# A change to a kernel

A Trainium2 kernel in raw Bass. Each change is traced through the code before it is run; then its result is given, and at the end why.

## The inputs

From the reference program:

~~~python
kernel_name = 'mk_adaln_d1_jaxref_r8_563a82'
_drawn_inputs = setup_inputs
def setup_inputs(seed: int=0):
    np.random.seed(seed)
    _w = jnp.asarray
    def _L0_attn_setup():
        import jax, jax.numpy as jnp
        import numpy as np
        D_HEAD = 64
        MASK_FILL = -1000000.0
        key = jax.random.key(seed)
        ks = jax.random.split(key, 5)
        batch, seq, d_model, n_heads, d_head = (4, 256, 128, 16, D_HEAD)
        bound_qkv = float(np.sqrt(6.0 / (d_model + n_heads * d_head)))
        bound_out = float(np.sqrt(6.0 / (d_head + n_heads * d_model)))
        return {'resid': jax.random.normal(ks[0], (batch, seq, d_model), dtype=jnp.float32), 'W_Q': jax.random.uniform(ks[1], (d_model, n_heads, d_head), jnp.float32, -bound_qkv, bound_qkv), 'W_K': jax.random.uniform(ks[2], (d_model, n_heads, d_head), jnp.float32, -bound_qkv, bound_qkv), 'W_V': jax.random.uniform(ks[3], (d_model, n_heads, d_head), jnp.float32, -bound_qkv, bound_qkv), 'W_out': jax.random.uniform(ks[4], (d_head, n_heads, d_model), jnp.float32, -bound_out, bound_out), 'b_out': jnp.zeros((d_model,), dtype=jnp.float32)}
    _L0_attn_in = _L0_attn_setup()
    def _L0_ffn_setup():
        import jax, jax.numpy as jnp
        import numpy as np
        from jax import lax
        D = 128
        H = 512
        E = 8
        TOPK = 2
        key = jax.random.key(seed)
        ks = jax.random.split(key, 7)
        s = 0.02
        return {'x': jax.random.normal(ks[0], (2, 256, D), dtype=jnp.float32), 'W1': jax.random.normal(ks[1], (E, D, H), dtype=jnp.float32) * s, 'b1': jnp.zeros((E, H), dtype=jnp.float32), 'W2': jax.random.normal(ks[2], (E, H, D), dtype=jnp.float32) * s, 'b2': jnp.zeros((E, D), dtype=jnp.float32), 'Wr': jax.random.normal(ks[3], (D, E), dtype=jnp.float32) * s, 'br': jnp.zeros((E,), dtype=jnp.float32)}
    _L0_ffn_in = _L0_ffn_setup()
    _L0_c = _w((lambda *s: np.random.randn(*s).astype(np.float32) * 0.05)(16, 128))
    _L0_wmod = _w((lambda *s: np.random.randn(*s).astype(np.float32) * 0.05)(128, 6 * 128) * 128 ** (-0.5))
    _d = {'L0_attn_resid': _L0_attn_in['resid'], 'L0_attn_W_Q': _L0_attn_in['W_Q'], 'L0_attn_W_K': _L0_attn_in['W_K'], 'L0_attn_W_V': _L0_attn_in['W_V'], 'L0_attn_W_out': _L0_attn_in['W_out'], 'L0_attn_b_out': _L0_attn_in['b_out'], 'L0_ffn_W1': _L0_ffn_in['W1'], 'L0_ffn_b1': _L0_ffn_in['b1'], 'L0_ffn_W2': _L0_ffn_in['W2'], 'L0_ffn_b2': _L0_ffn_in['b2'], 'L0_ffn_Wr': _L0_ffn_in['Wr'], 'L0_ffn_br': _L0_ffn_in['br'], 'L0_c': _L0_c, 'L0_wmod': _L0_wmod}
    _x0 = _d['L0_attn_resid']
    _d['L0_attn_resid'] = jax.random.normal(jax.random.fold_in(jax.random.key(seed), 1), (16, 512, 128), dtype=_x0.dtype)
    del _x0
    return _d
def setup_inputs(seed=0):
    import zlib
    import numpy as np
    out = dict(_drawn_inputs(seed))
    spreads = {'L0_attn_b_out': (0.0, 0.338),
     'L0_ffn_b1': (0.0, 0.8),
     'L0_ffn_b2': (0.0, 0.487),
     'L0_ffn_br': (0.0, 0.46)}
    factors = {'L0_attn_W_Q': 8.0,
     'L0_attn_W_K': 8.0,
     'L0_attn_W_V': 4.134,
     'L0_attn_W_out': 4.081,
     'L0_ffn_W1': 5.97,
     'L0_ffn_W2': 5.39,
     'L0_ffn_Wr': 3.655}
    for name, (base, spread) in spreads.items():
        noise = np.random.default_rng([zlib.crc32(name.encode()), seed]).standard_normal(out[name].shape)
        drawn = base * np.exp(spread * noise) if base else spread * noise
        out[name] = jnp.asarray(drawn.astype(out[name].dtype))
    for name, factor in factors.items():
        out[name] = (out[name] * factor).astype(out[name].dtype)
    return out
~~~

## The kernel

This version passes the check below. Parts that the changes do not touch are left out, as marked.

~~~python
from contextlib import ExitStack
import concourse.bass as bass
from concourse import mybir
F32 = mybir.dt.float32
F32R = mybir.dt.float32r
ALU = mybir.AluOpType
ACT = mybir.ActivationFunctionType
AX = mybir.AxisListType
ds = bass.ds
P = 128
EPS = 1e-5
NEG = -1e30
# ... lines 13 to 22 left out
def adaln_moe_kernel(nc, resid, W_Q, W_K, W_V, W_out, b_out, W1, b1, W2, b2, Wr, br, c_in, wmod, out):
    B, S, D = resid.shape
    NH, DH = W_Q.shape[1], W_Q.shape[2]
    E, _, H = W1.shape
    NT = S // P
    NP = NH // 2
    HC = H // P
# ... lines 30 to 33 left out
    with ExitStack() as ctx:
        def sb(name, shape, dt=F32, at=ctx):
            return at.enter_context(nc.sbuf_tensor(name, shape, dt))
        def sem(name):
            return ctx.enter_context(nc.semaphore(name))
        banks = ctx.enter_context(nc.psum_tensor("banks", [P, 8, 512], F32))
# ... lines 40 to 43 left out
        x_all = sb("x_all", [P, B * NT, D])
        ident = sb("ident", [P, P])
        mod_cols = sb("mod_cols", [P, 6, B])
        gate_a = sb("gate_a", [P, B, D])
        gate_b = sb("gate_b", [P, B, D])
        neg_half = sb("neg_half", [P, NT])
        b1_cols = sb("b1_cols", [P, E * HC])
        b2_rows = sb("b2_rows", [E, D])
        wr_sb = sb("wr_sb", [D, E])
        br_b = sb("br_b", [P, E])
        stats = sb("stats", [P, NT, 6])
        meanvar = sb("meanvar", [P, NT, 2])
        var_eps = sb("var_eps", [P, NT])
        rstd = sb("rstd", [P, NT])
        xn = sb("xn", [P, NT, D])
        hf = sb("hf", [P, S])
        def pair(per, b, p):
            return per * NP * b + per * p
        def wait_alone(engine, semaphore, count):
            engine.wait_ge(semaphore, count)
            engine.nop(nofuse=True)
# ... lines 65 to 78 left out
        with ExitStack() as pa:
# ... lines 80 to 100 left out
            with ExitStack() as ps:
# ... lines 102 to 130 left out
                with nc.Block() as block:
                    @block.sync
                    def _(sp):
                        sp.dma_start(c_rows, c_in).then_inc(load_rows, 16)
                        sp.dma_start(b1_rows, b1.rearrange("e (c p) -> (e c) p", p=P)).then_inc(load_rows, 16)
                        sp.dma_start(wmod_sb, wmod).then_inc(load_mod, 16)
                        for dst, src in zip(raw_w, (W_Q, W_K, W_V)):
                            sp.dma_start(dst, src.rearrange("d h c -> d (h c)")).then_inc(load_w, 16)
                        sp.dma_start(x_all[:, 0:NT, :], resid[0].rearrange("(t p) d -> p t d", p=P)).then_inc(x_in, 16)
                        sp.wait_ge(gates_ok, 1)
                        sp.dma_start(gates_dram, g_out).then_inc(gates_out, 16)
                        sp.wait_ge(gates_out, 16)
                        gv = gates_dram.rearrange("b (g d) -> g b d", g=2)
                        for g, dst in enumerate((gate_a, gate_b)):
                            sp.dma_start(dst[:, :, :], gv[g].partition_broadcast(P)).then_inc(gates_in, 16)
                        sp.wait_ge(gates_in, 32)
                    @block.gpsimd
                    def _(pool):
                        pool.memset(ident[:, :], 0.0).then_inc(pool_zero, 1)
                        pool.memset(mask_w[:, :], 0.0).then_inc(pool_zero, 1)
                        pool.memset(neg_half[:, :], -0.5).then_inc(pool_const, 1)
                        pool.wait_ge(pool_zero, 2)
                        pool.affine_select(out=ident[:, :], in_=ident[:, :], compare_op=ALU.not_equal, fill=1.0,
                                           base=0, pattern=[[-1, P]], channel_multiplier=1).then_inc(pool_const, 1)
                        pool.affine_select(out=mask_w[:, 384:512], in_=mask_w[:, 384:512], compare_op=ALU.is_ge,
                                           fill=NEG, base=0, pattern=[[-1, P]], channel_multiplier=1)\
                            .then_inc(pool_const, 1)
                        pool.dma_start(bo_b[:, :], b_out.partition_broadcast(P)).then_inc(load_kept, 16)
                        pool.dma_start(br_b[:, :], br.partition_broadcast(P)).then_inc(load_kept, 16)
                        pool.dma_start(b2_rows[:, :], b2).then_inc(load_kept, 16)
                        pool.dma_start(wr_sb[:, :], Wr).then_inc(load_kept, 16)
                        wo_v = W_out.rearrange("c (n two) d -> two c n d", two=2)
                        for half in range(2):
                            pool.dma_start(wo[half * DH:(half + 1) * DH, :, :], wo_v[half]).then_inc(load_kept, 16)
                        pool.wait_ge(load_kept, 96)
                    @block.tensor
                    def _(pe):
                        pe.wait_ge(pool_const, 3)
                        pe.wait_ge(load_rows, 32)
                        pe.transpose(g_bank[:, 0:B], c_rows, ident[0:B, 0:B])
                        pe.transpose(g_bank[:, B:B + E * HC], b1_rows, ident[0:E * HC, 0:E * HC]).then_inc(cols_ps, 1)
                        pe.wait_ge(silu_ok, 1)
                        pe.wait_ge(load_mod, 16)
                        for j in range(6):
                            pe.matmul(s_banks[0][:, j * B:(j + 1) * B], wmod_sb[:, j * D:(j + 1) * D], silu_c,
                                      start=True, stop=True)
                        for g, j in enumerate((2, 5)):
                            mm = pe.matmul(s_banks[1][0:B, g * D:(g + 1) * D], silu_c, wmod_sb[:, j * D:(j + 1) * D],
                                           start=True, stop=True)
                        mm.then_inc(mod_ps, 1)
                    @block.scalar
                    def _(act):
                        act.wait_ge(cols_ok, 2)
                        act.activation(e_c, c_cols, ACT.Exp, scale=-1.0).then_inc(exp_c, 1)
                    @block.vector
                    def _(dve):
                        done = [0]
                        def link(ins):
                            done[0] += 1
                            ins.then_inc(dve_chain, 1)
                            dve.wait_ge(dve_chain, done[0])
                        dve.wait_ge(cols_ps, 1)
                        dve.tensor_copy(c_cols, g_bank[:, 0:B]).then_inc(cols_ok, 1)
                        dve.tensor_copy(b1_cols[:, :], g_bank[:, B:B + E * HC]).then_inc(cols_ok, 1)
# ... lines 195 to 197 left out
                        dve.tensor_tensor(silu_c, c_cols, sig_c, ALU.mult).then_inc(silu_ok, 1)
# ... lines 199 to 206 left out
                        dve.scalar_tensor_tensor(out=g_out, in0=g_mag, scalar=GATE_MIN, in1=g_sign,
                                                 op0=ALU.max, op1=ALU.mult).then_inc(gates_ok, 1)
# ... lines 209 to 244 left out
            with nc.Block() as block:
                @block.sync
                def _(sp):
                    def dup(b, p):
                        for h in range(2):
                            src, dst = (0, DH) if h == 0 else (DH, 0)
                            sp.wait_ge(k_hi, pair(2, b, p) + h + 1)
                            sp.dma_start(k_hi2[dst:dst + DH, p % 2, h, :].bitcast(F32),
                                         k_hi2[src:src + DH, p % 2, h, :].bitcast(F32)).then_inc(k_dup[p % 2], 16)
                    def body(b, first, last):
                        if first:
                            dup(0, 0)
                        for p in range(NP):
                            if p == 0 and not last:
                                sp.wait_ge(x_in, 16 * b + 16)
                                sp.dma_start(x_all[:, ds((b + 1) * NT, NT), :],
                                             resid[ds(b + 1, 1)].rearrange("b (t p) d -> p (b t) d", p=P))\
                                    .then_inc(x_in, 16)
                            if not (last and p == NP - 1):
                                dup(*after(b, p))
                    batches(sp, body)
                @block.gpsimd
                def _(pool):
                    def inv_std(b):
                        wait_alone(pool, ln_mv, NT * b + NT)
                        pool.tensor_scalar(var_eps[:, :], meanvar[:, :, 1], EPS, 1.0, ALU.add, ALU.mult)\
                            .then_inc(ln_eps, 1)
                        pool.wait_ge(ln_eps, b + 1)
                        pool.tensor_tensor(rstd[:, :], var_eps[:, :], neg_half[:, :], ALU.pow).then_inc(ln_rstd, 1)
                    inv_std(0)
                    def body(b, first, last):
                        for p in range(NP):
                            if p == 5 and not last:
                                inv_std(b + 1)
                            for h in range(2):
                                wait_alone(pool, rden, pair(2, b, p) + h + 1)
                                for r in ROW_ORDER:
                                    at, n = ROW_AT[r], (r + 1) * P
                                    part = probs[:, p % 2, h, at:at + n]
                                    pool.tensor_scalar(part, part, rdenom[:, p % 2, 4 * h + r:4 * h + r + 1], 1.0,
                                                       ALU.mult, ALU.mult)\
                                        .then_inc(p_norm, 1)
                    batches(pool, body)
                @block.tensor
                def _(pe):
# ... lines 290 to 303 left out
                    def h_transposes(b):
                        pe.wait_ge(ln_xn, NT * b + NT)
                        for t in range(NT):
                            mm = pe.transpose(q_bank[:, t * P:(t + 1) * P], xn[:, t, :], ident[:, :])
                        mm.then_inc(lnT_ps, 1)
                    def scores(b, p, h, u, begin):
# ... lines 310 to 315 left out
                        for r in UNITS[u]:
# ... lines 317 to 321 left out
                            mm = pe.matmul(ps, q, k_rest[:, p % 2, h, 0:n], start=False, stop=True)
                        mm.then_inc(s_ps, 1)
# ... lines 324 to 328 left out
                    def transposes(b, p, u, begin):
# ... lines 330 to 344 left out
                        for h, c, r, at in T_UNITS[u]:
                            src = ROW_AT[r] + c * P
                            mm = pe.transpose(bank[:, at:at + P], probs[:, p % 2, h, src:src + P], ident[:, :])
                        mm.then_inc(t_ps, 1)
                    def weigh_values(b, p):
# ... lines 350 to 354 left out
                        for c in range(NT):
                            for h in range(2):
                                n = S - c * P
                                hc = (2 * p + h) * DH
                                mm = pe.matmul(g_bank[h * DH:(h + 1) * DH, c * P:S], v_sb[:, c, hc:hc + DH],
                                               probs_T[:, h, KEY_AT[c]:KEY_AT[c] + n], start=(c == 0), stop=(c == NT - 1))
                        mm.then_inc(z_ps, 1)
# ... lines 362 to 369 left out
                    def project_out(b, t, k_taken):
# ... lines 371 to 373 left out
                        for p in range(NP):
                            mm = pe.matmul(k_bank[:, t * P:(t + 1) * P], z_T[:, p, t * P:(t + 1) * P], wo[:, p, :],
                                           start=(p == 0), stop=(p == NP - 1))
                        if t == NT - 1:
                            mm.then_inc(o_ps, 1)
                    def body(b, first, last):
                        if first:
                            h_transposes(0)
                            project(0, 0, None)
                        for p in range(NP):
                            begin = first and p == 0
                            prev, prev2 = before(b, p), two_before(b, p)
                            scores(b, p, 0, 0, begin)
                            if not (last and p == NP - 1):
# ... lines 388 to 391 left out
                                if p == 3 and not first:
# ... lines 393 to 396 left out
                            if not (first and p < 2):
                                weigh_values(*prev2)
                            out_tiles = list(range(NT)) if p == 2 and not first else []
                            if not begin:
                                transposes(*prev, 0, first and p == 1)
                                transposes(*prev, 1, first and p == 1)
# ... lines 403 to 407 left out
                            if p == 6 and not last:
# ... lines 409 to 422 left out
                    end = B - 1
# ... lines 424 to 430 left out
                @block.scalar
                def _(act):
                    def h_evac(b):
                        act.wait_ge(lnT_ps, b + 1)
                        if not isinstance(b, int) or b > 0:
                            act.wait_ge(h_rest, b)
                        act.activation(hf[:, :], q_bank, ACT.Identity, bias=mod_cols[:, 0, ds(b, 1)],
                                       scale=mod_cols[:, 1, ds(b, 1)]).then_inc(h_full, 1)
# ... lines 439 to 452 left out
                    def exponentials(b, p, h, rows):
                        for r in rows:
                            i = 4 * h + ROW_ORDER.index(r)
# ... lines 456 to 458 left out
                            act.activation(part, part, ACT.Exp, bias=neg_max[:, p % 2, col:col + 1], scale=-1.0,
                                           accum_out=denom[:, p % 2, col:col + 1]).then_inc(p_exp, 1)
                    h_evac(0)
                    round_qk(0, 0, False)
                    def body(b, first, last):
                        for p in range(NP):
                            begin = first and p == 0
                            prev = before(b, p)
                            if not (last and p == NP - 1):
                                round_qk(*after(b, p), not begin)
                            exponentials(b, p, 0, ROW_ORDER)
                            if not begin:
                                evac_T(*prev, 1, first and p == 1)
# ... lines 472 to 476 left out
                            if p == 6 and not last:
                                h_evac(b + 1)
# ... lines 479 to 483 left out
                    evac_T(B - 1, NP - 1, 1, False)
                    evac_T(B - 1, NP - 1, 3, False)
                @block.vector
                def _(dve):
                    def ln_stats(b):
                        dve.wait_ge(x_in, 16 * b + 16)
                        for t in range(NT):
                            dve.bn_stats(stats[:, t, :], x_all[:, ds(b * NT + t, 1), :].rearrange("p a d -> p (a d)"))\
                                .then_inc(ln_stat, 1)
                        for t in range(NT):
                            wait_alone(dve, ln_stat, NT * b + t + 1)
                            dve.bn_aggr(meanvar[:, t, :], stats[:, t, :]).then_inc(ln_mv, 1)
                    def ln_apply(b):
# ... lines 497 to 499 left out
                        for t in range(NT):
                            dve.tensor_scalar(xn[:, t, :], x_all[:, ds(b * NT + t, 1), :].rearrange("p a d -> p (a d)"),
                                              meanvar[:, t, 0:1], rstd[:, t:t + 1], ALU.subtract, ALU.mult)\
                                .then_inc(ln_xn, 1)
                    def split_h(b):
                        dve.wait_ge(h_full, b + 1)
                        if not isinstance(b, int) or b > 0:
                            dve.wait_ge(qk_ps, pair(2, b, 0))
                        dve.tensor_copy(h_hi[:, :], hf[:, :]).then_inc(h_rounded, 1)
                        dve.wait_ge(h_rounded, b + 1)
                        dve.tensor_tensor(h_lo[:, :], hf[:, :], h_hi[:, :].bitcast(F32), ALU.subtract).then_inc(h_rest, 1)
                    def rest_q(b, p, h):
                        own, other = slice(h * DH, (h + 1) * DH), slice((1 - h) * DH, (2 - h) * DH)
                        dve.wait_ge(q_hi, pair(2, b, p) + h + 1)
                        dve.tensor_tensor(q_split[other, p % 2, h, :], q_bank[own, :],
                                          q_split[own, p % 2, h, :].bitcast(F32), ALU.subtract).then_inc(q_lo, 1)
                    def rest_k(b, p, h):
                        own = slice(h * DH, (h + 1) * DH)
                        dve.wait_ge(k_hi, pair(2, b, p) + h + 1)
                        dve.tensor_tensor(k_rest[own, p % 2, h, :], k_bank[own, :],
                                          k_hi2[own, p % 2, h, :].bitcast(F32), ALU.subtract).then_inc(k_lo, 1)
# ... lines 521 to 530 left out
                    def mask_and_max(b, p, h, u, early):
# ... lines 532 to 534 left out
                        for r in UNITS[u]:
                            at, n, col = ROW_AT[r], (r + 1) * P, ROW_IN_BANK[r]
                            dve.tensor_tensor_reduce(out=probs[:, p % 2, h, at:at + n], in0=s_banks[u][:, col:col + n],
                                                     in1=mask_w[:, 512 - n:512], scale=-SCALE, scalar=BIG,
                                                     op0=ALU.add, op1=ALU.min,
                                                     accum_out=neg_max[:, p % 2, 4 * h + r:4 * h + r + 1])\
                                .then_inc(s_masked, 1)
                    def invert_sums(b, p, h):
                        dve.wait_ge(p_exp, pair(8, b, p) + 4 * h + 4)
                        dve.reciprocal(rdenom[:, p % 2, 4 * h:4 * h + 4], denom[:, p % 2, 4 * h:4 * h + 4])\
# ... lines 545 to 548 left out
                    def add_bias(b):
                        dve.wait_ge(o_ps, b + 1)
                        dve.tensor_tensor(attn[:, :, :], k_bank.rearrange("p (t d) -> p t d", t=NT),
                                          bo_b[:, :].unsqueeze(1).broadcast_to([P, NT, D]), ALU.add).then_inc(o_biased, 1)
                    def add_attention(b):
                        dve.wait_ge(o_biased, b + 1)
                        dve.tensor_tensor(attn[:, :, :], attn[:, :, :],
                                          gate_a[:, ds(b, 1), :].broadcast_to([P, NT, D]), ALU.mult).then_inc(o_gated, 1)
                        dve.wait_ge(o_gated, b + 1)
                        xs = x_all[:, ds(b * NT, NT), :]
                        dve.tensor_tensor(xs, xs, attn[:, :, :], ALU.add).then_inc(x_mid, 1)
                    ln_stats(0)
                    ln_apply(0)
                    split_h(0)
# ... lines 563 to 566 left out
                    def body(b, first, last):
                        for p in range(NP):
                            begin = first and p == 0
                            early = first and p < 2
                            prev = before(b, p)
                            has_next = not (last and p == NP - 1)
                            if p == 3 and not first:
                                add_bias(b - 1)
                            if not (first and p < 3):
# ... lines 576 to 587 left out
                            if not begin:
                                evac_T(*prev, 0, first and p == 1)
# ... lines 590 to 595 left out
                            if p == 6 and not last:
                                split_h(b + 1)
# ... lines 598 to 601 left out
                            if p == 3 and not first:
                                add_attention(b - 1)
                            if p == 4 and not last:
                                ln_stats(b + 1)
                            if p == 5 and not last:
                                ln_apply(b + 1)
                    batches(dve, body)
                    end = B - 1
                    evac_z(end, NP - 3)
                    invert_sums(end, NP - 1, 1)
                    evac_z(end, NP - 2)
                    for u in (0, 2, 4):
                        evac_T(end, NP - 1, u, False)
                    evac_z(end, NP - 1)
                    add_bias(end)
                    add_attention(end)
        with ExitStack() as pb:
            def sbb(name, shape, dt=F32):
                return sb(name, shape, dt, pb)
            h_hi_all = sbb("h_hi_all", [P, B * S], F32R)
            h_lo_all = sbb("h_lo_all", [P, B * S], F32R)
            w1_hi = sbb("w1_hi", [P, E, H], F32R)
            w1_lo = sbb("w1_lo", [P, E, H], F32R)
# ... lines 625 to 630 stand in the diff
            chosen = sbb("chosen", [P, NT, E])
            shifted = sbb("shifted", [P, NT, E])
            expd = sbb("expd", [P, NT, E])
            kept = sbb("kept", [P, NT, E])
            w_now = sbb("w_now", [P, NT, E])
# ... lines 636 to 753 stand in the diff
                            cols = slice(c * P, (c + 1) * P)
                            h1, h2 = h_hi_all[:, ds(b * S, S)], h_lo_all[:, ds(b * S, S)]
                            pe.matmul(banks[:, c, :], w1_hi[:, e, cols], h1, start=True, stop=False)
                            pe.matmul(banks[:, c, :], w1_hi[:, e, cols], h2, start=False, stop=False)
                            pe.matmul(banks[:, c, :], w1_lo[:, e, cols], h1, start=False, stop=True).then_inc(hid_ps, 1)
                    def second_layer(b, e, begin):
                        pe.wait_ge(hid, HC * (E * b + e + 1))
                        if not begin:
                            pe.wait_ge(y_acc, NT * (E * b + e - 1))
                        for t in range(NT):
                            for c in range(HC):
                                mm = pe.matmul(banks[:, 4 + e % 2, t * P:(t + 1) * P], hidden[:, e % 2, c, t * P:(t + 1) * P],
                                               w2_sb[:, e, c, :], start=(c == 0), stop=(c == HC - 1))
# ... lines 767 to 793 stand in the diff
                                y = banks[:, 4 + e % 2, t * P:(t + 1) * P]
                                w = wts[:, ds(b * NT + t, 1), e:e + 1].rearrange("p a e -> p (a e)")
                                if e == 0:
                                    dve.tensor_scalar(acc[:, t, :], y, w, None, ALU.mult).then_inc(y_acc, 1)
                                else:
# ... lines 799 to 815 stand in the diff
                            .then_inc(stored, 16)
                    batches(sp, body)
                    sp.wait_ge(stored, 16 * B)
_INS = ["L0_attn_resid", "L0_attn_W_Q", "L0_attn_W_K", "L0_attn_W_V", "L0_attn_W_out", "L0_attn_b_out",
        "L0_ffn_W1", "L0_ffn_b1", "L0_ffn_W2", "L0_ffn_b2", "L0_ffn_Wr", "L0_ffn_br", "L0_c", "L0_wmod"]
def kernel(**inputs):
    import numpy as _np
    import concourse.bacc as _bacc
    from concourse import mybir as _mybir
    from concourse.bass_utils import run_bass_kernel_spmd as _run
    nc = _bacc.Bacc("TRN2", target_bir_lowering=False, num_devices=1)
    arrays, args = {}, []
    for name in _INS:
        a = _np.ascontiguousarray(inputs[name])
        arrays[f"in_{name}_dram"] = a
        args.append(nc.dram_tensor(f"in_{name}_dram", a.shape, _mybir.dt.from_np(a.dtype), kind="ExternalInput").ap())
    shape = inputs["L0_attn_resid"].shape
    args.append(nc.dram_tensor("out_0_dram", shape, _mybir.dt.from_np(_np.dtype("float32")), kind="ExternalOutput").ap())
    adaln_moe_kernel(nc, *args)
    r = _run(nc, [arrays], core_ids=[0])
    return r.results[0]["out_0_dram"]
~~~

## The check

Each version is built for the chip and then run in the instruction-level simulator with its race detector on. The run must end, and the outputs must be finite and agree with the reference within bounds. A version can fail by a data race, a semaphore race, a deadlock, NaN or inf, wrong values, a read of memory that it has not written, or a refusal by the build. The simulator fills memory that was never written with NaN and refuses most reads of bytes that still belong to an earlier tile.

## Change 1, to the kernel above

~~~diff
--- before.py
+++ after.py
@@ -625,6 +625,7 @@
             w2_sb = sbb("w2_sb", [P, E, HC, D])
             hidden = sbb("hidden", [P, 2, HC, S])
             w1_raw = hidden[:, :, :, :].rearrange("p a c s -> p (a c) s")
+            assert H == S and E == 2 * HC
             wts = sbb("wts", [P, B * NT, E])
             logits = sbb("logits", [P, NT, E])
             top = sbb("top", [P, NT, E])
@@ -636,118 +637,52 @@
             w_sum = sbb("w_sum", [P, NT])
             w_rsum = sbb("w_rsum", [P, NT])
             w_T = sbb("w_T", [E, S])
+            b2_part = sbb("b2_part", [P, NT, D])
             acc = sbb("acc", [P, NT, D])
+            y_result = sbb("y_result", [P, NT, D])
+            hT_bank, wT_bank = banks[:, 6, :], banks[0:E, 6, :]
+            logit_bank, b2_bank = banks[:, 7, 0:NT * E], banks[:, 7, :]
             def tile_of(x, b, t):
                 return x[:, ds(b * NT + t, 1), :].rearrange("p a d -> p (a d)")
-            load_w1, load_w2, w1_split = sem("load_w1"), sem("load_w2"), sem("w1_split")
+            load_w1 = [sem(f"load_w1_{i}") for i in range(E)]
+            load_w2, w1_hi_ok, w1_split = sem("load_w2"), sem("w1_hi_ok"), sem("w1_split")
             r_stat, r_mv, r_eps, r_rstd, r_xn = (sem(f"r_{n}") for n in ("stat", "mv", "eps", "rstd", "xn"))
             r_T_ps, r_full, r_hi, r_lo = (sem(f"r_{n}") for n in ("T_ps", "full", "hi", "lo"))
-            r_logit_ps, r_shift, r_exp, r_w, r_wT_ps, r_wT, r_b2_ps = (
-                sem(f"r_{n}") for n in ("logit_ps", "shift", "exp", "w", "wT_ps", "wT", "b2_ps"))
+            r_logit_ps, r_shift, r_exp, r_w, r_wT_ps, r_wT, r_b2_ps, r_wts, r_x = (
+                sem(f"r_{n}") for n in ("logit_ps", "shift", "exp", "w", "wT_ps", "wT", "b2_ps", "wts", "x"))
             r_chain = sem("r_chain")
-            with nc.Block() as block:
-                @block.sync
-                def _(sp):
-                    sp.dma_start(w1_raw, W1.rearrange("e d h -> d e h")).then_inc(load_w1, 16)
-                    sp.dma_start(w2_sb[:, :, :, :], W2.rearrange("e (c p) d -> p e c d", p=P)).then_inc(load_w2, 16)
-                    sp.wait_ge(load_w2, 16)
-                @block.vector
-                def _(dve):
-                    CHAIN = 7 + NT
-                    with dve.Fori(0, B) as b:
-                        links = [0]
-                        def link(ins):
-                            links[0] += 1
-                            ins.then_inc(r_chain, 1)
-                            wait_alone(dve, r_chain, CHAIN * b + links[0])
-                        for t in range(NT):
-                            dve.bn_stats(stats[:, t, :], tile_of(x_all, b, t)).then_inc(r_stat, 1)
-                        for t in range(NT):
-                            wait_alone(dve, r_stat, NT * b + t + 1)
-                            dve.bn_aggr(meanvar[:, t, :], stats[:, t, :]).then_inc(r_mv, 1)
-                        dve.wait_ge(r_rstd, b + 1)
-                        for t in range(NT):
-                            dve.tensor_scalar(xn[:, t, :], tile_of(x_all, b, t), meanvar[:, t, 0:1], rstd[:, t:t + 1],
-                                              ALU.subtract, ALU.mult).then_inc(r_xn, 1)
-                        dve.wait_ge(r_full, b + 1)
-                        dve.tensor_copy(h_hi_all[:, ds(b * S, S)], hf[:, :]).then_inc(r_hi, 1)
-                        dve.wait_ge(r_hi, b + 1)
-                        dve.tensor_tensor(h_lo_all[:, ds(b * S, S)], hf[:, :], h_hi_all[:, ds(b * S, S)].bitcast(F32),
-                                          ALU.subtract).then_inc(r_lo, 1)
-                        dve.wait_ge(r_logit_ps, b + 1)
-                        link(dve.tensor_tensor(logits[:, :, :], banks[:, 1, 0:NT * E].rearrange("p (t e) -> p t e", t=NT),
-                                               br_b[:, :].unsqueeze(1).broadcast_to([P, NT, E]), ALU.add))
-                        for t in range(NT):
-                            link(dve.max(out=top[:, t, :], in_=logits[:, t, :]))
-                        dve.tensor_tensor(shifted[:, :, :], logits[:, :, :],
-                                          top[:, :, 0:1].broadcast_to([P, NT, E]), ALU.subtract).then_inc(r_shift, 1)
-                        link(dve.tensor_tensor(chosen[:, :, :], logits[:, :, :],
-                                               top[:, :, 1:2].broadcast_to([P, NT, E]), ALU.is_ge))
-                        dve.wait_ge(r_exp, b + 1)
-                        link(dve.tensor_tensor(kept[:, :, :], expd[:, :, :], chosen[:, :, :], ALU.mult))
-                        link(dve.tensor_reduce(w_sum[:, :], kept[:, :, :], AX.X, ALU.add))
-                        link(dve.reciprocal(w_rsum[:, :], w_sum[:, :]))
-                        dve.tensor_tensor(w_now[:, :, :], kept[:, :, :],
-                                          w_rsum[:, :].unsqueeze(2).broadcast_to([P, NT, E]), ALU.mult).then_inc(r_w, 1)
-                        dve.tensor_tensor(wts[:, ds(b * NT, NT), :], kept[:, :, :],
-                                          w_rsum[:, :].unsqueeze(2).broadcast_to([P, NT, E]), ALU.mult)
-                        dve.wait_ge(r_wT_ps, b + 1)
-                        dve.tensor_copy(w_T[:, :], banks[0:E, 2, :]).then_inc(r_wT, 1)
-                        dve.wait_ge(r_b2_ps, b + 1)
-                        link(dve.tensor_tensor(acc[:, :, :], banks[:, 3, :].rearrange("p (t d) -> p t d", t=NT),
-                                               gate_b[:, ds(b, 1), :].broadcast_to([P, NT, D]), ALU.mult))
-                        xs = x_all[:, ds(b * NT, NT), :]
-                        dve.tensor_tensor(xs, xs, acc[:, :, :], ALU.add)
-                        assert links[0] == CHAIN - 1
-                        link(dve.memset(w_sum[:, :], 0.0))
-                    dve.wait_ge(load_w1, 16)
-                    dve.tensor_copy(w1_hi[:, :, :], w1_raw).then_inc(w1_split, 1)
-                    dve.wait_ge(w1_split, 1)
-                    dve.tensor_tensor(w1_lo[:, :, :], w1_raw, w1_hi[:, :, :].bitcast(F32), ALU.subtract)
-                @block.gpsimd
-                def _(pool):
-                    with pool.Fori(0, B) as b:
-                        wait_alone(pool, r_mv, NT * b + NT)
-                        pool.tensor_scalar(var_eps[:, :], meanvar[:, :, 1], EPS, 1.0, ALU.add, ALU.mult).then_inc(r_eps, 1)
-                        pool.wait_ge(r_eps, b + 1)
-                        pool.tensor_tensor(rstd[:, :], var_eps[:, :], neg_half[:, :], ALU.pow).then_inc(r_rstd, 1)
-                @block.scalar
-                def _(act):
-                    with act.Fori(0, B) as b:
-                        act.wait_ge(r_T_ps, b + 1)
-                        act.activation(hf[:, :], banks[:, 0, :], ACT.Identity, bias=mod_cols[:, 3, ds(b, 1)],
-                                       scale=mod_cols[:, 4, ds(b, 1)]).then_inc(r_full, 1)
-                        act.wait_ge(r_shift, b + 1)
-                        act.activation(expd[:, :, :], shifted[:, :, :], ACT.Exp).then_inc(r_exp, 1)
-                @block.tensor
-                def _(pe):
-                    with pe.Fori(0, B) as b:
-                        pe.wait_ge(r_xn, NT * b + NT)
-                        for t in range(NT):
-                            mm = pe.transpose(banks[:, 0, t * P:(t + 1) * P], xn[:, t, :], ident[:, :])
-                        mm.then_inc(r_T_ps, 1)
-                        pe.wait_ge(r_full, b + 1)
-                        for t in range(NT):
-                            mm = pe.matmul(banks[:, 1, t * E:(t + 1) * E], hf[:, t * P:(t + 1) * P], wr_sb[:, :],
-                                           start=True, stop=True)
-                        mm.then_inc(r_logit_ps, 1)
-                        pe.wait_ge(r_w, b + 1)
-                        for t in range(NT):
-                            mm = pe.matmul(banks[0:E, 2, t * P:(t + 1) * P], w_now[:, t, :], ident[:, :],
-                                           start=True, stop=True)
-                        mm.then_inc(r_wT_ps, 1)
-                        pe.wait_ge(r_wT, b + 1)
-                        for t in range(NT):
-                            mm = pe.matmul(banks[:, 3, t * P:(t + 1) * P], w_T[:, t * P:(t + 1) * P], b2_rows[:, :],
-                                           start=True, stop=True)
-                        mm.then_inc(r_b2_ps, 1)
             hid_ps, hid, y_ps, y_acc = sem("hid_ps"), sem("hid"), sem("y_ps"), sem("y_acc")
             y_gated, y_out, stored = sem("y_gated"), sem("y_out"), sem("stored")
-            y_result = sbb("y_result", [P, NT, D])
             with nc.Block() as block:
                 @block.tensor
                 def _(pe):
+                    def route(b, stage):
+                        if stage == 0:
+                            pe.wait_ge(r_xn, NT * b + NT)
+                            for t in range(NT):
+                                mm = pe.transpose(hT_bank[:, t * P:(t + 1) * P], xn[:, t, :], ident[:, :])
+                            mm.then_inc(r_T_ps, 1)
+                        if stage == 1:
+                            pe.wait_ge(r_full, b + 1)
+                            for t in range(NT):
+                                mm = pe.matmul(logit_bank[:, t * E:(t + 1) * E], hf[:, t * P:(t + 1) * P],
+                                               wr_sb[:, :], start=True, stop=True)
+                            mm.then_inc(r_logit_ps, 1)
+                        if stage == 2:
+                            pe.wait_ge(r_w, b + 1)
+                            for t in range(NT):
+                                mm = pe.matmul(wT_bank[:, t * P:(t + 1) * P], w_now[:, t, :], ident[:, :],
+                                               start=True, stop=True)
+                            mm.then_inc(r_wT_ps, 1)
+                        if stage == 3:
+                            pe.wait_ge(r_wT, b + 1)
+                            for t in range(NT):
+                                mm = pe.matmul(b2_bank[:, t * P:(t + 1) * P], w_T[:, t * P:(t + 1) * P],
+                                               b2_rows[:, :], start=True, stop=True)
+                            mm.then_inc(r_b2_ps, 1)
                     def first_layer(b, e, begin):
+                        if e == 0:
+                            pe.wait_ge(r_lo, b + 1)
                         for c in range(HC):
                             if not begin:
                                 pe.wait_ge(hid, HC * (E * b + e - 1) + c + 1)
@@ -767,27 +702,121 @@
                         mm.then_inc(y_ps, 1)
                     def body(b, first, last):
                         for e in range(E):
+                            if first:
+                                pe.wait_ge(w1_split, e + 1)
                             first_layer(b, e, first and e == 0)
+                            if first and e == 1:
+                                pe.wait_ge(load_w2, 16)
                             if e > 0:
                                 second_layer(b, e - 1, first and e < 3)
+                            if not last and e in (2, 3, 5, 6):
+                                route(b + 1, (2, 3, 5, 6).index(e))
                         second_layer(b, E - 1, False)
+                    for stage in range(4):
+                        route(0, stage)
                     batches(pe, body)
+                @block.gpsimd
+                def _(pool):
+                    def inv_std(b):
+                        wait_alone(pool, r_mv, NT * b + NT)
+                        pool.tensor_scalar(var_eps[:, :], meanvar[:, :, 1], EPS, 1.0, ALU.add, ALU.mult).then_inc(r_eps, 1)
+                        pool.wait_ge(r_eps, b + 1)
+                        pool.tensor_tensor(rstd[:, :], var_eps[:, :], neg_half[:, :], ALU.pow).then_inc(r_rstd, 1)
+                    inv_std(0)
+                    with pool.Fori(1, B) as b:
+                        inv_std(b)
                 @block.scalar
                 def _(act):
+                    def h_evac(b):
+                        act.wait_ge(r_T_ps, b + 1)
+                        act.activation(hf[:, :], hT_bank, ACT.Identity, bias=mod_cols[:, 3, ds(b, 1)],
+                                       scale=mod_cols[:, 4, ds(b, 1)]).then_inc(r_full, 1)
+                    def logit_exp(b):
+                        act.wait_ge(r_shift, b + 1)
+                        act.activation(expd[:, :, :], shifted[:, :, :], ACT.Exp).then_inc(r_exp, 1)
                     def body(b, first, last):
                         for e in range(E):
                             if not (first and e < 2):
                                 act.wait_ge(y_ps, E * b + e - 1)
+                            if first and e < 2:
+                                act.wait_ge(w1_split, HC * (e + 1))
                             for c in range(HC):
                                 act.wait_ge(hid_ps, HC * (E * b + e) + c + 1)
                                 act.activation(hidden[:, e % 2, c, :], banks[:, c, :], ACT.Gelu,
                                                bias=b1_cols[:, e * HC + c:e * HC + c + 1]).then_inc(hid, 1)
+                            if e == 3 and not last:
+                                h_evac(b + 1)
+                            if e == 4 and not last:
+                                logit_exp(b + 1)
+                    h_evac(0)
+                    logit_exp(0)
                     batches(act, body)
                 @block.vector
                 def _(dve):
+                    CHAIN = 6 + NT
+                    links = [0]
+                    def link(b, ins):
+                        links[0] += 1
+                        ins.then_inc(r_chain, 1)
+                        wait_alone(dve, r_chain, CHAIN * b + links[0])
+                    def norm_stats(b):
+                        links[0] = 0
+                        for t in range(NT):
+                            dve.bn_stats(stats[:, t, :], tile_of(x_all, b, t)).then_inc(r_stat, 1)
+                        for t in range(NT):
+                            wait_alone(dve, r_stat, NT * b + t + 1)
+                            dve.bn_aggr(meanvar[:, t, :], stats[:, t, :]).then_inc(r_mv, 1)
+                    def norm_rows(b):
+                        dve.wait_ge(r_rstd, b + 1)
+                        for t in range(NT):
+                            dve.tensor_scalar(xn[:, t, :], tile_of(x_all, b, t), meanvar[:, t, 0:1], rstd[:, t:t + 1],
+                                              ALU.subtract, ALU.mult).then_inc(r_xn, 1)
+                    def split_h(b):
+                        dve.wait_ge(r_full, b + 1)
+                        dve.tensor_copy(h_hi_all[:, ds(b * S, S)], hf[:, :]).then_inc(r_hi, 1)
+                        dve.wait_ge(r_hi, b + 1)
+                        dve.tensor_tensor(h_lo_all[:, ds(b * S, S)], hf[:, :], h_hi_all[:, ds(b * S, S)].bitcast(F32),
+                                          ALU.subtract).then_inc(r_lo, 1)
+                    def choose(b):
+                        dve.wait_ge(r_logit_ps, b + 1)
+                        link(b, dve.tensor_tensor(logits[:, :, :], logit_bank.rearrange("p (t e) -> p t e", t=NT),
+                                                  br_b[:, :].unsqueeze(1).broadcast_to([P, NT, E]), ALU.add))
+                        for t in range(NT):
+                            link(b, dve.max(out=top[:, t, :], in_=logits[:, t, :]))
+                        dve.tensor_tensor(shifted[:, :, :], logits[:, :, :],
+                                          top[:, :, 0:1].broadcast_to([P, NT, E]), ALU.subtract).then_inc(r_shift, 1)
+                        link(b, dve.tensor_tensor(chosen[:, :, :], logits[:, :, :],
+                                                  top[:, :, 1:2].broadcast_to([P, NT, E]), ALU.is_ge))
+                    def weights(b):
+                        dve.wait_ge(r_exp, b + 1)
+                        link(b, dve.tensor_tensor(kept[:, :, :], expd[:, :, :], chosen[:, :, :], ALU.mult))
+                        link(b, dve.tensor_reduce(w_sum[:, :], kept[:, :, :], AX.X, ALU.add))
+                        link(b, dve.reciprocal(w_rsum[:, :], w_sum[:, :]))
+                        rsum = w_rsum[:, :].unsqueeze(2).broadcast_to([P, NT, E])
+                        dve.tensor_tensor(w_now[:, :, :], kept[:, :, :], rsum, ALU.mult).then_inc(r_w, 1)
+                        dve.tensor_tensor(wts[:, ds(b * NT, NT), :], kept[:, :, :], rsum, ALU.mult).then_inc(r_wts, 1)
+                    def weights_T(b):
+                        dve.wait_ge(r_wT_ps, b + 1)
+                        dve.tensor_copy(w_T[:, :], wT_bank).then_inc(r_wT, 1)
+                    def add_b2(b):
+                        dve.wait_ge(r_b2_ps, b + 1)
+                        link(b, dve.tensor_tensor(b2_part[:, :, :], b2_bank.rearrange("p (t d) -> p t d", t=NT),
+                                                  gate_b[:, ds(b, 1), :].broadcast_to([P, NT, D]), ALU.mult))
+                        xs = x_all[:, ds(b * NT, NT), :]
+                        dve.tensor_tensor(xs, xs, b2_part[:, :, :], ALU.add).then_inc(r_x, 1)
+                        wait_alone(dve, r_x, b + 1)
+                        assert links[0] == CHAIN
+                    def split_w1(e):
+                        dve.wait_ge(load_w1[e], 16)
+                        dve.tensor_copy(w1_hi[:, e, :], w1_raw[:, e, :]).then_inc(w1_hi_ok, 1)
+                        dve.wait_ge(w1_hi_ok, e + 1)
+                        dve.tensor_tensor(w1_lo[:, e, :], w1_raw[:, e, :], w1_hi[:, e, :].bitcast(F32),
+                                          ALU.subtract).then_inc(w1_split, 1)
+                    STEPS = [norm_stats, norm_rows, None, split_h, choose, weights, weights_T, add_b2]
                     def body(b, first, last):
                         if not first:
                             dve.wait_ge(y_out, b)
+                        dve.wait_ge(r_wts, b + 1)
                         for e in range(E):
                             dve.wait_ge(y_ps, E * b + e + 1)
                             for t in range(NT):
@@ -799,17 +828,32 @@
                                     dve.wait_ge(y_acc, NT * (E * b + e - 1) + t + 1)
                                     dve.scalar_tensor_tensor(out=acc[:, t, :], in0=y, scalar=w, in1=acc[:, t, :],
                                                              op0=ALU.mult, op1=ALU.add).then_inc(y_acc, 1)
+                            if not last and STEPS[e]:
+                                STEPS[e](b + 1)
                         dve.wait_ge(y_acc, NT * E * b + NT * E)
                         dve.tensor_tensor(acc[:, :, :], acc[:, :, :],
                                           gate_b[:, ds(b, 1), :].broadcast_to([P, NT, D]), ALU.mult).then_inc(y_gated, 1)
                         dve.wait_ge(y_gated, b + 1)
+                        dve.wait_ge(r_x, b + 1)
                         if not first:
                             dve.wait_ge(stored, 16 * b)
                         dve.tensor_tensor(y_result[:, :, :], acc[:, :, :], x_all[:, ds(b * NT, NT), :], ALU.add)\
                             .then_inc(y_out, 1)
+                    norm_stats(0)
+                    norm_rows(0)
+                    split_h(0)
+                    choose(0)
+                    weights(0)
+                    weights_T(0)
+                    for e in range(E):
+                        split_w1(e)
+                    add_b2(0)
                     batches(dve, body)
                 @block.sync
                 def _(sp):
+                    for e in range(E):
+                        sp.dma_start(w1_raw[:, e, :], W1[e]).then_inc(load_w1[e], 16)
+                    sp.dma_start(w2_sb[:, :, :, :], W2.rearrange("e (c p) d -> p e c d", p=P)).then_inc(load_w2, 16)
                     def body(b, first, last):
                         sp.wait_ge(y_out, b + 1)
                         sp.dma_start(out[ds(b, 1)].rearrange("b (t p) d -> p (b t) d", p=P), y_result[:, :, :])\
~~~

### Trace

1. The hunks, in order.
- Hunk 1: an assertion `H == S and E == 2 * HC` is added for the view `w1_raw` over `hidden`.
- Hunk 2a: `b2_part` is new and `y_result` moves. `hT_bank` and `wT_bank` lie in bank 6, `logit_bank` and `b2_bank` in bank 7. `load_w1` becomes a list of E semaphores, and `w1_hi_ok`, `r_wts` and `r_x` are new.
- Hunk 2b: the separate routing block is removed, with its waits on `r_*`, `load_w1` and `load_w2`.
- Hunk 2c: PE gets `route(b, stage)` and a wait on `r_lo` in `first_layer`.
- Hunk 3a: the PE body gets waits on `w1_split` and `load_w2`, and calls `route(b + 1, ...)` at e in (2, 3, 5, 6), with four stages for batch 0 beforehand.
- Hunk 3b: gpsimd gets `inv_std`. ACT gets `h_evac`, `logit_exp` and a wait on `w1_split`.
- Hunk 3c: DVE gets the routing steps, `split_w1`, `STEPS` and a wait on `r_wts`.
- Hunk 4: DVE calls `STEPS[e](b + 1)` after each expert, waits on `r_x`, and runs a prologue. SP loads W1 per expert, then W2.

2. View and shapes. NT = 4, HC = 4, E = 8, S = H = 512, B = 16. `hidden` is [P, 2, 4, 512], so `w1_raw[:, e, :]` is `hidden[:, e // 4, e % 4, :]`. The assertion holds: 512 = 512 and 8 = 2·4. The new `b2_part` is 4·128·4 = 2048 bytes per partition, a small growth.

3. Does ACT overwrite raw W1 too early? For e = 0 ACT writes slots 0..3 of the view after `act.wait_ge(w1_split, HC * (e + 1))`, which is 4, so experts 0..3 are split. For e = 1 it waits for 8, so all are. At e = 2 the engine has passed both. Each `split_w1(e)` waits on its own `load_w1[e]` at 16, so no two DMAs share that count. Closed by the `w1_split` wait.

4. Does PE read weights before they exist? `pe.wait_ge(w1_split, e + 1)` precedes each first-batch `first_layer`. DVE waits on `w1_hi_ok` before the `w1_lo` instruction that increments `w1_split`, so both halves are covered. W2 is first read in `second_layer(0, 0)` at e = 1, after `pe.wait_ge(load_w2, 16)`. Closed.

5. Prologue for batch 0, in values. DVE brings `r_stat` to 4 and `r_mv` to 4. gpsimd raises `r_rstd` to 1, and DVE raises `r_xn` to 4. PE stage 0 gives `r_T_ps` = 1, and ACT `h_evac(0)` gives `r_full` = 1. PE stage 1 gives `r_logit_ps` = 1. DVE `split_h(0)` and `choose(0)` give `r_lo` = 1 and `r_shift` = 1. ACT gives `r_exp` = 1, and `weights(0)` gives `r_w` = 1. PE stage 2, `weights_T(0)` and stage 3 follow. DVE splits W1 and runs `add_b2(0)`. The links are 1 + 4 + 1 + 3 + 1 = 10 = CHAIN, so the assertion in `add_b2` holds. The prologue runs through.

6. Banks 6 and 7. Stage 2 overwrites bank 6 after PE waited on `r_full`, so ACT has read it. Stage 0 of batch 1 follows PE's wait on `r_wT`, so DVE has read it. Stage 3 overwrites bank 7 after `r_w`, which is later than the linked logits read. Stage 1 of batch 1 follows PE's wait on `r_xn` for batch 1, issued by DVE after the wait on the `add_b2(0)` link. Both banks are kept apart by these waits, as the Trainium skill's PSUM page asks (guard by bank and quadrant).

7. Is `hf` overwritten under a reader? `h_evac(1)` waits for `r_T_ps` ≥ 2. PE reaches stage 0 of batch 1 only after `first_layer(0, 0)` waited on `r_lo` ≥ 1, so the DVE split is finished, and its own logits matmuls are earlier; the Trainium skill's page on TensorE says matmuls complete in program order. Closed.

8. Now the interleave in batch 0 (first true, last false). PE at trip e does `first_layer(0, e)`, `second_layer(0, e - 1)`, then possibly `route`. Each `second_layer` increments `y_ps` once through `mm.then_inc(y_ps, 1)`. After trip e, `y_ps` = e. DVE at trip e waits `dve.wait_ge(y_ps, E * b + e + 1)`, so `y_ps` ≥ e + 1, and only then runs `STEPS[e](1)`. DVE trip e is therefore released by PE trip e + 1.

9. Stage 0, at PE e = 2: PE waits `r_xn` ≥ 8. The producer is `norm_rows(1)` = `STEPS[1]`, which needs `y_ps` ≥ 2. `second_layer(0, 1)` in PE trip 2 comes before `route`, so `y_ps` = 2. It passes.

10. Stage 1, at PE e = 3: PE waits `r_full` ≥ 2. ACT runs `h_evac(1)` at the end of its trip 3, which needs `hid_ps` up to 16 (PE `first_layer(0, 3)`, already issued), `y_ps` ≥ 2 and `r_T_ps` ≥ 2. It passes.

11. ACT at e = 4: `logit_exp(1)` waits `r_shift` ≥ 2, from `choose(1)` = `STEPS[4]`, which needs `y_ps` ≥ 5. PE trip 5 issues `first_layer(0, 5)`, needing `hid` of expert 4 from ACT gelus that precede `logit_exp`, then `second_layer(0, 4)`, making `y_ps` = 5. DVE then runs `choose(1)`, and ACT gives `r_exp` = 2. It passes.

12. Stage 2, at PE e = 5: after `second_layer(0, 4)`, PE runs `route(1, 2)`, since `(2, 3, 5, 6).index(5)` is 2. It executes `pe.wait_ge(r_w, b + 1)` with b = 1, so `r_w` ≥ 2. Who raises `r_w` to 2? Only `weights(1)`, which is `STEPS[5]`. DVE reaches it after `y_ps` ≥ 6 in its trip e = 5. The sixth increment belongs to `second_layer(0, 5)`, which PE issues in trip e = 6, after this wait. PE holds `y_ps` at 5 while waiting on `r_w`; DVE holds `r_w` at 1 while waiting on `y_ps`. No other engine increments either one.

13. Could ACT break the cycle? ACT trip 5 needs `y_ps` ≥ 4 and `hid_ps` of expert 5, both available, so it completes. Trip 6 needs `y_ps` ≥ 5, which holds, and then `hid_ps` for expert 6, which PE has not issued. It stops too. SP waits on `y_out`, also unreachable.

14. Stage 3 at e = 6 has the same shape: `r_wT` comes from `STEPS[6]`, needing `y_ps` ≥ 7 from PE trip 7. It is not reached.

15. Other places. `wts` is covered by `r_wts`, and `acc` is no longer shared with the b2 term. The gpsimd overwrite of `rstd` for batch 1 follows `r_mv` ≥ 8, after DVE issued `norm_rows(0)`; the Trainium skill's PSUM page states that VectorE's queue is strict FIFO. DVE's prologue waits on `r_full` and `r_logit_ps` also lie between. The body of `batches` is left out, but every call passes `first` and `last`, and with B = 16 some batch has `last` false, for which the cycle stands.

16. Weighing: the cycle of step 12 is independent of timing and occurs in the first batch. No race, unwritten read or refused operand was found earlier. The forecast is a hang, PE on `r_w` ≥ 2 and DVE on `y_ps` ≥ 6.

Verdict before the run: it deadlocks (chance of passing: 3 in 100).

### Result

The version deadlocked.

~~~text
DeadlockException: Deadlock detected!
simulate(): machine quiescent with 25 timeline(s) still parked — deadlock:
  Core 0: DVE waits for PE, PE waits for DVE.
  The program has branches, so an instruction said to be still to come may never run.
  Core 0: DVE is stuck at I-7019 (EventSemaphore, just before kernel.py:829): y_ps (Sem180) is 5 and must be >= 6. PE I-5705 (Matmult, kernel.py:700) would add 1, but comes 33 instructions after I-5667, where PE is stuck; 18 more instructions would add to it.
  Core 0: PE is stuck at I-5667 (Matmult, kernel.py:674): r_
~~~

## Trying a fix

Steps 12 and 14 found this. The message's `y_ps` at 5, wanted at 6, is DVE before `STEPS[5]`; the increment at I-5705 lies behind PE's wait at I-5667, whose name is cut to `r_`, the `r_w` of stage 2. Stage 3 would repeat the slip.

~~~diff
--- before.py
+++ after.py
@@ -710,6 +710,6 @@
                             if e > 0:
                                 second_layer(b, e - 1, first and e < 3)
-                            if not last and e in (2, 3, 5, 6):
-                                route(b + 1, (2, 3, 5, 6).index(e))
+                            if not last and e in (2, 3, 6, 7):
+                                route(b + 1, (2, 3, 6, 7).index(e))
                         second_layer(b, E - 1, False)
                     for stage in range(4):
~~~

Stage 2 now follows `second_layer(b, 5)`, which frees `weights`, and stage 3 follows `second_layer(b, 6)`, which frees `weights_T`. `add_b2` finds `r_b2_ps` raised before `second_layer(b, 7)`. The order of the stages on banks 6 and 7 is unchanged, and no count or allocation changes. The risk left is a race or a wrong value in later batches, which the hang had hidden, or something in the left-out `batches`; both look small. Chance of passing: 90 in 100.

The patched version passed the check.

The run confirms that stage 2 behind `second_layer(b, 5)` and stage 3 behind `second_layer(b, 6)` end the hang, with no race or wrong value reported; the patched version was not run on a chip. It cures the fault by moving two stages, each with its wait and its matmuls, and adds no new wait. The two moves were not tested apart.

## Why change 1 failed

The deciding rule comes from the code: DVE's step e needs work from PE trip e + 1, so PE cannot wait on that step in trip e. It may do so in trip e + 1, once `second_layer(b, e)` is issued. Before the change the routing had a block of its own, and none of its waits there was on `y_ps`.

A chip would hang too (not run). The semaphore counts are the same there, and the Trainium skill's page on debugging hangs names unsatisfiable semaphore waits as a cause.

The trace in hindsight. Step 12 decided it, resting on step 8's count that `y_ps` = e after PE trip e; the first run bears both out. Steps 5, 9 and 11 hold on a recount, and step 13 correctly leaves ACT short of expert 6.

Step 14's second fault is real by the code but was not reached; the patched version mends it together with the first. Step 15 noted that `batches` is left out, and the first run settles that its first batch enters the cycle.

That run stopped in batch 0 and could not settle the race closures in steps 6 and 7 for later batches. The patched version keeps those waits and the order of the four stages, and it passed with the race detector on, which supports them for that version.

To carry over. When side work is interleaved into a loop shared by two in-order engines, write each engine's trip as a semaphore count, and check that every wait placed in the producer's trip e is met by consumer steps that need from the producer, directly or through another engine, only increments that it issues before that wait.
